# A change to a kernel

A Trainium2 kernel in raw Bass. Each change is traced through the code before it is run; then its result is given, and at the end why.

## The kernel

This version passes the check below. Parts that the changes do not touch are left out, as marked.

~~~python
import concourse.bass as bass
from concourse import mybir
from contextlib import ExitStack
def mamba_moe_block(nc, x, w_in, conv_w, conv_b, w_x, w_dt, b_dt, a_log, d_skip, w_out, gate_w,
                    packs, fc2_b, ident_in, tri_in, prio_in, restart_in, tiles_in, rows_in, out):
    fp32 = mybir.dt.float32
    u32 = mybir.dt.uint32
    ALU = mybir.AluOpType
    ACT = mybir.ActivationFunctionType
    AX = mybir.AxisListType
    P = 128
    B, L, DM = x.shape
    KM = DM // P
    ND = w_out.shape[1]
    DIN = ND * P
    R = w_dt.shape[0]
    N = a_log.shape[1] // ND
# ... lines 18 to 20 left out
    TC = 512
    NT = TC // P
    CPB = L // TC
    NC = B * CPB
    TT = NC * NT
    E = gate_w.shape[2]
# ... lines 27 to 32 left out
    NST = ST // P
    NS = 2
    NG = N // NS
    DAR = 4
    SLOT_TILES = (TOPK * B * L + E * (ST - 1)) // ST
    TILES_IN = tiles_in.shape[1]
    MAXT = B * L // ST
    assert packs.shape[2] == PACK and packs.shape[0] == E + 2 and NC % 2 == 0
    assert SLOT_TILES <= TILES_IN
    xf = x.rearrange("b (t p) d -> p (b t) d", p=P)
    xc = x.rearrange("b (c t p) d -> (b c) p t d", p=P, t=NT)
    outc = out.rearrange("b (c t p) d -> (b c) p t d", p=P, t=NT)
    def dram(name, shape):
        return nc.dram_tensor(name, shape, fp32, kind="Internal").ap()
    bc_dram = dram("bc_rows", [2, 2, N, TC])
    xnT_dram = dram("xn_transposed", [NC, P, KM * TC])
# ... lines 49 to 54 stand in the diff
    xsl = x_slots.rearrange("(g t p) d -> g p t d", p=P, t=NST)
    yr = y_rows[TRASH:TRASH + TOPK * B * L, :].rearrange("(k c t p) d -> k c p t d", k=TOPK, t=NT, p=P)
    ctx = ExitStack()
    with ctx:
        def sb(name, shape, dt=fp32):
            return ctx.enter_context(nc.sbuf_tensor(name, shape, dt))
        def pb(name):
            return ctx.enter_context(nc.psum_tensor(name, [P, 512], fp32))
        def sem(name):
            return ctx.enter_context(nc.semaphore(name))
        ident = sb("ident", [P, P])
        tiles = sb("tiles", [P, TILES_IN])
        rows_of = sb("rows_of", [P, NC * TOPK * NT + 2 * NST])
        win = sb("win", [P, KM, 2 * DIN])
        wx = sb("wx", [P, ND, XD])
        wdt = sb("wdt", [R, DIN])
        wout = sb("wout", [P, ND, DM])
        gw = sb("gw", [P, KM, E])
        cw = sb("cw", [P, ND, TAPS])
        cb = sb("cb", [P, ND])
        bdt = sb("bdt", [P, ND])
        al = sb("al", [P, ND * N])
        am = sb("am", [P, ND * N])
# ... lines 78 to 84 stand in the diff
                             for i in range(4))
        U = [U0, U1]
        gy = [region[:, i * TOPK * NT * DM:(i + 1) * TOPK * NT * DM].rearrange("p (k d) -> p k d", d=DM)
              for i in range(2)]
        scanbuf = sb("scanbuf", [P, 12 * NS * TC])
        tables = [scanbuf[:, i * TT * E:(i + 1) * TT * E] for i in range(14)]
        lgT = [scanbuf[0:E, (14 + i) * TC:(15 + i) * TC] for i in range(2)]
        def group(i):
            return scanbuf[:, i * NS * TC:(i + 1) * NS * TC].rearrange("p (n t) -> p n t", n=NS)
        h = [group(i) for i in range(3)]
        hC = [group(3 + i) for i in range(3)]
        dA = [group(6 + i) for i in range(DAR)]
        se = [group(10)[:, i, :] for i in range(2)]
        sw = [group(11)[:, i, :] for i in range(2)]
        spreadbuf = sb("spreadbuf", [P, 4 * NS * TC])
        Bb = [spreadbuf[:, i * NS * TC:(i + 1) * NS * TC].rearrange("p (n t) -> p n t", n=NS) for i in (0, 1)]
        Cb = [spreadbuf[:, i * NS * TC:(i + 1) * NS * TC].rearrange("p (n t) -> p n t", n=NS) for i in (2, 3)]
# ... lines 102 to 106 left out
        lo = 2 * P + TT * 6
        mean, var, dev, rstd, ra, rb = (early[:, lo + i * TT:lo + (i + 1) * TT] for i in range(6))
        top = early[:, lo + 6 * TT:lo + 9 * TT].rearrange("p (k t) -> p k t", k=TOPK)
        prio, restart = early2[:, 0:TT * E], early2[:, TT * E:2 * TT * E]
        big = scanbuf[:, 8 * NS * TC:8 * NS * TC + TILES_IN * E]
        xn_early = [group(8 + i) for i in range(2)]
        comb = sb("comb", [P, TT * (E + 1)])
        cnt = sb("cnt", [P, E])
        one_e = sb("one_e", [P, E])
        incl = sb("incl", [P, E])
        base = sb("base", [P, E])
        tef = sb("tef", [P, TILES_IN])
        te = sb("te", [P, TILES_IN], u32)
        slot = sb("slot", [P, NC * TOPK * NT], u32)
        wk = sb("wk", [P, NC * TOPK * NT])
        ix = [sb(f"ix{i}", [P, TOPK * NT], u32) for i in range(4)]
        xa = sb("xa", [P, 2, NT, DM])
        xnT = [sb(f"xnT{i}", [P, KM, TC]) for i in range(2)]
        xnTs = sb("xnTs", [P, KM, TC])
        xr = sb("xr", [P, ND, HALO + TC])
        xdb = sb("xdb", [XD, TC])
        combT = sb("combT", [E + 1, TC])
        state = sb("state", [P, ND * N])
        wp = [sb(f"wp{i}", [P, PACK]) for i in range(2)]
# ... lines 131 to 137 stand in the diff
        def expert(i, n):
            at = 2 * NST * ROW + i * 512
            return moebuf[:, at:at + 512].rearrange("p (n t) -> p n t", n=n)
        xsT, ys, eact = ([expert(2 * k + i, n) for i in range(2)] for k, n in enumerate((KM, NST, NF)))
        iy = [sb(f"iy{i}", [P, NST], u32) for i in range(4)]
        trash = [rows_of[:, NC * TOPK * NT + i * NST:NC * TOPK * NT + (i + 1) * NST] for i in range(2)]
        y = [pb(f"y{i}") for i in range(4)]
        fh = [pb(f"fh{i}") for i in range(3)]
        po = pb("po")
        dBu, yT = y[0:2], y[2:4]
        s_mark = sem("waits_taken")
        s_const0 = sem("routing_constants_loaded")
        s_const = sem("constants_loaded")
        s_am = sem("decay_exponentiated")
        s_init = sem("constants_set")
        s_made = sem("constants_made")
        s_xq = [sem(f"x_quarter_{i}") for i in range(4)]
        s_v = sem("vector_steps")
# ... lines 156 to 171 left out
        s_zf = sem("slots_zeroed")
# ... lines 173 to 208 left out
        s_h = sem("h_ready")
        s_st = sem("state_kept")
# ... lines 211 to 214 left out
        s_mv = [sem(f"expert_fc2_weights_{i}") for i in range(2)]
        s_mx = [sem(f"slot_rows_{i}") for i in range(2)]
        s_mw2 = sem("expert_fc2_scaled")
        s_mT = sem("slot_rows_transposed")
        s_mTc = sem("slot_rowsT_copied")
        s_mf1 = sem("expert_gate_half_ready")
        s_mf2 = sem("expert_up_half_ready")
        s_mg = sem("expert_gelu_ready")
        s_ma = sem("expert_product_ready")
        s_m2 = sem("expert_fc2_ready")
        s_my = sem("slot_out_copied")
        s_mys = [sem(f"slot_out_scattered_{i}") for i in range(2)]
        s_row = sem("row_numbers_staged")
        s_iy = sem("output_rows_made")
        s_gy = [sem(f"rows_gathered_{i}") for i in range(2)]
# ... lines 230 to 235 stand in the diff
        VFRONT = 4
        NQ = NC * 2 * 2 * NG
        LEAD = 3
        side = [("inx", 0, j) for j in range(ND)] + [("xp", 0), ("dt", 0, 0), ("dt", 0, 1)]
        for c in range(NC):
            side += [("dt", c, 2)] + [("back", c - 1, 2)] * (c > 0)
            side += [("dt", c, 3)] + [("back", c - 1, 3)] * (c > 0)
            side += [("out", c - 1, 0), ("out", c - 1, 1)] * (c > 0)
            side += [("inx", c + 1, j) for j in range(ND)] * (c < NC - 1)
            side += [("ct", c), ("res", c, 0), ("res", c, 1), ("res", c, 2), ("res", c, 3), ("back", c, 0)]
            side += [("xp", c + 1), ("dt", c + 1, 0)] * (c < NC - 1) + [("back", c, 1)]
            side += [("dt", c + 1, 1)] * (c < NC - 1)
        side += [("back", NC - 1, 2), ("back", NC - 1, 3), ("out", NC - 1, 0), ("out", NC - 1, 1)]
        before = {job: i for i, job in enumerate(side)}
        def after(*job):
            return before[job] + 1
        def at_least(eng, sem, count):
            if count > 0:
                eng.wait_ge(sem, count)
        def place(q):
            return q // 32, q % 32 // 16, q % 16 // 2, q % 32 // 16 * 2 + q % 2, q // 2
        FIRST, PERIOD = 69, 3
        SHARED, SPERIOD = 2, 8
# ... lines 259 to 265 left out
        def shared_at(s):
            c, step = divmod(s - SHARED, SPERIOD)
            return (c, step) if 0 <= c < NC else (None, None)
# ... lines 269 to 273 left out
        def over_e(r):
            return r.unsqueeze(2).to_broadcast([P, TT, E])
# ... lines 276 to 284 left out
        def _(sp):
# ... lines 286 to 288 left out
            for i in range(4):
                sp.dma_start(xall[:, i * 8 * DM:(i + 1) * 8 * DM].rearrange("p (t d) -> p t d", d=DM),
                             xf[:, i * 8:(i + 1) * 8, :]).then_inc(s_xq[i], 16)
# ... lines 292 to 302 left out
            def load_x(c):
                at_least(sp, s_xst, c * 16)
# ... lines 305 to 317 left out
            def load_stage(c):
                turn, j = c // 4, c % 4
                sp.wait_ge(s_xrs[c // 2], 32)
                at_least(sp, s_sc[j], turn * TOPK * NT * 16)
                sp.dma_start(stage[j][:, :, 0:DM], xn_dram[c].rearrange("p (t d) -> p t d", d=DM))\
                    .then_inc(s_st2[j], 16)
            def load_rows(i):
# ... lines 325 to 327 left out
                at_least(sp, s_mT, i - 1)
                at_least(sp, s_iy, i - 1)
                sp.dma_start(xs[i % 2][:, :, :], xsl[i]).then_inc(s_mx[i % 2], 16)
            def load_fc1(i):
# ... lines 332 to 334 left out
                at_least(sp, s_ma, i - 1)
                sp.dma_start(wp[i % 2][:, 0:W2], weights[:, 0:W2]).then_inc(s_mw[i % 2], 16)
                return weights
            def load_fc2(i, weights):
                at_least(sp, s_m2, i - 1)
# ... lines 340 to 343 left out
            def load_B(k):
                c, g = k // (2 * NG), k % NG
                at_least(sp, s_dBu, 4 * (k - 1))
                if k % (2 * NG) == 0:
                    sp.wait_ge(s_bcd, (c + 1) * 16)
                sp.dma_start(Bb[k % 2], bc_dram[c % 2, 0, g * NS:(g + 1) * NS, :].partition_broadcast(P))\
                    .then_inc(s_B[k % 2], 16)
            def load_C(k):
                c, g = k // (2 * NG), k % NG
                at_least(sp, s_hC, 2 * (k - 1))
                sp.dma_start(Cb[k % 2], bc_dram[c % 2, 1, g * NS:(g + 1) * NS, :].partition_broadcast(P))                    .then_inc(s_C[k % 2], 16)
# ... lines 355 to 361 left out
            for s in range(NQ):
# ... lines 363 to 368 left out
                if tile_at(s, -2) is not None:
# ... lines 370 to 372 left out
                elif tile_at(s, -1) is not None:
                    load_fc2(tile_at(s, -1), weights)
                if tile_at(s, 2) is not None and tile_at(s, 2) + 2 < SLOT_TILES:
# ... lines 376 to 379 left out
                turn, step = divmod(s - SHARED, SPERIOD)
                if step == 5 and 2 <= turn < NC - 1:
                    load_shared_xnT(turn + 1)
                if step == 0 and 1 <= turn <= NC:
                    store_shared(turn - 1)
                if step == 2 and 1 <= turn < NC:
# ... lines 386 to 389 left out
                if unit is not None and unit[0] == 0 and unit[1] == TOPK - 1 and unit[3] == 0:
# ... lines 391 to 394 left out
                elif r == 20:
                    sp.wait_ge(s_xst, (c + 1) * 16)
                    at_least(sp, s_pst, c * 16)
# ... lines 398 to 427 left out
        def _(pe):
            pe.wait_ge(s_const0, 32)
            def turn_xn(c):
                pe.wait_ge(s_xn, (c + 1) * NT)
                at_least(pe, s_xnT, (c - 1) * KM)
                for t in range(NT):
                    for m in range(KM):
                        at = (c * NT + t) * DM + m * P
                        mm = pe.transpose(y[2 * (c % 2) + m][:, t * P:(t + 1) * P], xall[:, at:at + P], ident[:, :])
                mm.then_inc(s_T, 1)
            def logits(c):
                pe.wait_ge(s_xnT, (c + 1) * KM)
                at_least(pe, s_lgTc, c - 1)
# ... lines 441 to 450 left out
            def rank():
                pe.wait_ge(s_init, INIT)
# ... lines 453 to 455 left out
            def shared_in(c, f, half):
                if half == 0:
                    if f < 2:
                        at_least(pe, s_oc, 2 * c)
                        at_least(pe, s_a, ND * c)
                    elif f == 3:
                        pe.wait_ge(s_g, ND * c + 1)
                    bank = gate_bank[f]
                else:
                    if f < 3:
                        pe.wait_ge(s_g, ND * c + f + 2)
                    else:
                        pe.wait_ge(s_a, ND * c + 1)
                    bank = up_bank[f]
                if c >= 2 and half == 0 and f == 0:
                    pe.wait_ge(s_xsh, (c - 1) * 16)
                src = xnT[c] if c < 2 else xnTs
                ft = f % NF + (0 if half else NF)
                for m in range(KM):
                    mm = pe.matmul(bank[:, :], w1[f // NF][:, m, ft * P:(ft + 1) * P], src[:, m, :],
                                   start=(m == 0), stop=(m == KM - 1))
                mm.then_inc(s_f1, 1)
            def shared_out(c, half, t):
                pe.wait_ge(s_a, ND * c + ND)
                tok = (half * 2 + t) * P
                for f in range(ND):
                    mm = pe.matmul(out_bank[half][:, t * DM:(t + 1) * DM], act[:, f, tok:tok + P],
                                   w2[f // NF][:, f % NF, :], start=(f == 0), stop=(f == ND - 1))
                if t == 1:
                    mm.then_inc(s_o, 1)
            def enter(*job):
                at_least(pe, s_sv, before[job])
# ... lines 488 to 495 left out
            def gate_project(c, i):
                enter("res", c, i)
                lo = DIN + i // 2 * 2 * P
                for t in range(2):
                    tok = (i % 2 * 2 + t) * P
                    for m in range(KM):
                        mm = pe.matmul(po[:, t * 2 * P:(t + 1) * 2 * P], xnT[c % 2][:, m, tok:tok + P],
                                       win[:, m, lo:lo + 2 * P], start=(m == 0), stop=(m == KM - 1))
# ... lines 504 to 515 left out
            def turn_weights(c):
                enter("ct", c)
                for t in range(NT):
                    at = (c * NT + t) * (E + 1)
                    mm = pe.transpose(po[0:E + 1, t * P:(t + 1) * P], comb[:, at:at + E + 1], ident[:, :])
# ... lines 521 to 527 left out
            def out_project(c, half, t):
# ... lines 529 to 531 left out
                rows = po[:, t * DM:(t + 1) * DM]
                pe.matmul(rows, combT[:, tok:tok + P], b2[:, :], start=True, stop=False)
                for d in range(ND):
                    mm = pe.matmul(rows, gated[:, d, tok:tok + P], wout[:, d, :], start=False, stop=(d == ND - 1))
                if t == 1:
                    mm.then_inc(s_sf, 1)
            def turn_rows(i):
                pe.wait_ge(s_mx[i % 2], (i // 2 + 1) * 16)
                at_least(pe, s_my, i - 1)
# ... lines 541 to 546 left out
            def expert_in(i, bank, first, done):
                for f in range(NF):
                    ft = first + f
# ... lines 550 to 553 left out
            def expert_gate(i):
# ... lines 555 to 557 left out
                at_least(pe, s_mg, i)
                expert_in(i, 1, NF, s_mf1)
            def expert_up(i):
                at_least(pe, s_ma, i)
# ... lines 562 to 571 left out
            def skip_term(q):
                c, p, g, d, k = place(q)
                at_least(pe, s_yg, 2 * (q // 16) + q % 2 - 1)
# ... lines 575 to 578 left out
            def state_sum(q):
# ... lines 580 to 582 left out
                for i in range(NS):
# ... lines 584 to 594 left out
                if c == 2:
                    pe.wait_ge(s_const, NCONST)
                if 2 <= c < 2 + ND:
                    in_project(0, c - 2)
            logits(NC - 1)
            turn_logits(NC - 2)
            turn_logits(NC - 1)
            x_project(0, 0)
            x_project(0, 1)
            step_project(0, 0)
            step_project(0, 1)
            rank()
            pe.wait_ge(s_rkc, 1)
            pe.wait_ge(s_made, 1 + ND)
            pe.wait_ge(s_ws2, 2)
            for s in range(NQ):
# ... lines 611 to 616 stand in the diff
                    step_project(c, 3)
                elif r in (1, 3) and c > 0:
                    turn_back(c - 1, 2 + r // 2)
                elif r in (4, 5, 6, 7) and c > 0:
                    out_project(c - 1, (r - 4) // 2, r % 2)
                elif r in (8, 9, 10, 11) and c + 1 < NC:
                    in_project(c + 1, r - 8)
                elif r == 12:
                    turn_weights(c)
                elif r == 13:
                    gate_project(c, 0)
                elif r == 17:
                    gate_project(c, 2)
                elif r == 19:
                    turn_back(c, 0)
                elif r in (20, 21) and c + 1 < NC:
                    x_project(c + 1, r - 20)
                elif r == 22 and c + 1 < NC:
                    step_project(c + 1, 0)
                elif r == 23:
# ... lines 637 to 651 stand in the diff
                    expert_out(tile_at(s, 4))
                if tile_at(s, 2) is not None:
                    expert_up(tile_at(s, 2))
                if tile_at(s, -1) is not None:
                    turn_rows(tile_at(s, -1))
                if r == 14:
                    gate_project(c, 1)
                elif r == 18:
                    gate_project(c, 3)
            state_sum(NQ - 2)
            state_sum(NQ - 1)
            for s in range(NQ, FIRST + PERIOD * (SLOT_TILES - 1) + 5):
                if tile_at(s, 4) is not None:
                    expert_out(tile_at(s, 4))
                if tile_at(s, 2) is not None:
                    expert_up(tile_at(s, 2))
            turn_back(NC - 1, 2)
            turn_back(NC - 1, 3)
            for half in range(2):
                out_project(NC - 1, half, 0)
                out_project(NC - 1, half, 1)
        @block.scalar
# ... lines 674 to 683 stand in the diff
                    sa.wait_ge(s_lgT, c - 1)
                    sa.wait_ge(s_xts[c % 2], (c // 2 - 1) * 16)
                dst = xnT[c] if c < 2 else xn_early[c % 2]
                for m in range(KM):
                    sa.activation(dst[:, m, :], y[2 * (c % 2) + m][:, :], ACT.Copy).then_inc(s_xnT, 1)
                if c >= 2:
                    sa.wait_ge(s_xnT, (c + 1) * KM)
                    sa.dma_start(xnT_dram[c].rearrange("p (k t) -> p k t", k=KM), dst).then_inc(s_xts[c % 2], 16)
            def copy_logits(c):
                sa.wait_ge(s_lgT, c + 1)
                at_least(sa, s_lgf, c - 1)
                sa.activation(lgT[c % 2], fh[c % 2][0:E, :], ACT.Copy).then_inc(s_lgTc, 1)
            def exp_and_log():
                sa.preload_act_table_set("natural_log_exp_and_others")
            def take_inx(c, j):
# ... lines 699 to 703 left out
                sa.activation(xr[:, j, HALO:], po[:, :], ACT.Copy)
                at_least(sa, s_ns, 32 * (c - 2) + 18)
                at_least(sa, s_du, (c - 1) * ND)
                sa.activation(U[c % 2][:, j, :], po[:, :], ACT.Identity, scale=cw[:, j, HALO:TAPS],
                              bias=cb[:, j:j + 1]).then_inc(s_sv, 1)
            def silu_u(c, j):
                sa.wait_ge(s_tap, c * ND * HALO + (5, 6, 11, 12)[j])
                sa.activation(U[c % 2][:, j, :], U[c % 2][:, j, :], ACT.Silu).then_inc(s_u, 1)
            def silu_gate(c, i):
                sa.wait_ge(s_sf, after("res", c, i))
                at_least(sa, s_yg, 2 * (2 * c + i // 2))
                if c == 0 and i == 0:
                    sa.wait_ge(s_rt, 1)
                half = i % 2
                sa.activation(sresT[:, 2 * half:2 * half + 2, :], po[:, :].rearrange("p (t d) -> p t d", t=2),
# ... lines 719 to 724 stand in the diff
                sa.activation(combT[:, :], po[0:E + 1, :], ACT.Copy).then_inc(s_sv, 1)
            def take_xp(c):
                sa.wait_ge(s_sf, after("xp", c))
                at_least(sa, s_bcd, c * 16)
                sa.activation(xdb[:, :], po[0:XD, :], ACT.Copy).then_inc(s_sv, 1)
            def softplus_split(c, d):
                m = c * ND + d
                sa.wait_ge(s_sf, after("dt", c, d))
                at_least(sa, s_t2, m - 1)
                sa.activation(se[d % 2], po[:, :], ACT.Abs, bias=bdt[:, d:d + 1]).then_inc(s_ab, 1)
                at_least(sa, s_dA, 32 * (c - 1) + 16 * (d // 2) + 14 + d % 2 + 1)
                at_least(sa, s_du, m - ND + 1)
                if c == 0:
                    sa.wait_ge(s_xrs[2], 32)
                sa.activation(delta[:, d, :], po[:, :], ACT.Relu, bias=bdt[:, d:d + 1]).then_inc(s_sv, 1)
# ... lines 740 to 742 left out
            def softplus_sum(c, d):
                m = c * ND + d
                sa.wait_ge(s_ex, m + 1)
                at_least(sa, s_l, m - 1)
                at_least(sa, s_t1, m - 1)
                sa.activation(sw[d % 2], se[d % 2], ACT.Identity, bias=1.0).then_inc(s_w, 1)
            def softplus_log(c, d):
                sa.wait_ge(s_w, c * ND + d + 1)
                at_least(sa, s_dBu, 2 * (32 * (c - 1) + 16 * (d // 2) + 14 + d % 2 + 1))
                if c == 0:
                    sa.wait_ge(s_xrs[3], 32)
                sa.activation(du[:, d, :], sw[d % 2], ACT.Ln).then_inc(s_l, 1)
            def decay(q):
                c, p, g, d, k = place(q)
                if g == 0:
                    sa.wait_ge(s_dl, c * ND + d + 1)
                at_least(sa, s_h, 2 * (q - DAR + 1))
                for i in range(NS):
# ... lines 761 to 766 stand in the diff
                sa.activation(xsT[i % 2][:, :, :], fh[0][:, :].rearrange("p (k s) -> p k s", k=KM), ACT.Copy)\
                    .then_inc(s_mTc, 1)
            def scale_fc2(i):
                sa.wait_ge(s_mv[i % 2], (i // 2 + 1) * 16)
                for f in range(NF):
                    e = sa.activation(w2[i % 2][:, f, :], w2[i % 2][:, f, :], ACT.Copy,
                                      scale=wp[i % 2][:, MU + f:MU + f + 1])
                e.then_inc(s_mw2, 1)
            def gelu(i):
                sa.wait_ge(s_mf1, i + 1)
                at_least(sa, s_m2, i - 1)
                for f in range(NF):
                    e = sa.activation(eact[i % 2][:, f, :], fh[1][:, f * ST:(f + 1) * ST], ACT.Gelu,
                                      bias=wp[i % 2][:, B1 + NF + f:B1 + NF + f + 1])
                e.then_inc(s_mg, 1)
                exp_and_log()
            def copy_out(i):
                sa.wait_ge(s_m2, i + 1)
                at_least(sa, s_mys[i % 2], i // 2 * NST * 16)
                sa.activation(ys[i % 2][:, :, :], fh[0][:, :].rearrange("p (t d) -> p t d", d=DM), ACT.Copy)\
                    .then_inc(s_my, 1)
            def shared_gelu(c, f):
                sa.wait_ge(s_f1, 8 * c + f + 1)
                at_least(sa, s_o, 2 * c)
                sa.activation(act[:, f, :], gate_bank[f][:, :], ACT.Gelu,
                              bias=wp[f // NF][:, B1 + NF + f % NF:B1 + NF + f % NF + 1]).then_inc(s_g, 1)
            for c in range(NC):
                copy_xnT(c)
                if c >= 1:
                    copy_logits(c - 1)
                if 2 <= c < 2 + ND:
                    if c == 2:
# ... lines 799 to 807 stand in the diff
            sa.wait_ge(s_lsub, 1)
            sa.activation(tables[1], tables[1], ACT.Exp).then_inc(s_lexp, 1)
            sa.activation(am[:, :], al[:, :], ACT.Exp).then_inc(s_am, 1)
            take_xp(0)
            for d in range(2):
                softplus_split(0, d)
            for d in range(2):
                softplus_exp(0, d)
            for d in range(2):
                softplus_sum(0, d)
            for d in range(2):
                softplus_log(0, d)
            sa.wait_ge(s_made, 1 + ND)
            sa.wait_ge(s_rt, 1)
            for q in range(LEAD):
                decay(q)
            for s in range(NQ):
# ... lines 825 to 830 stand in the diff
                        shared_gelu(sc, f)
                    exp_and_log()
                if tile_at(s, 0) is not None:
                    copy_rowsT(tile_at(s, 0))
                if tile_at(s, 1) is not None:
                    gelu(tile_at(s, 1))
                if tile_at(s, 5) is not None:
                    copy_out(tile_at(s, 5))
                if tile_at(s, 2) is not None:
                    scale_fc2(tile_at(s, 2))
                if r == 0:
                    softplus_split(c, 2)
                elif r == 1:
                    if c > 0:
                        take_back(c - 1, 2)
# ... lines 846 to 896 left out
            for s in range(NQ, FIRST + PERIOD * (SLOT_TILES - 1) + 6):
                if tile_at(s, 5) is not None:
                    copy_out(tile_at(s, 5))
                if tile_at(s, 2) is not None:
                    scale_fc2(tile_at(s, 2))
            take_back(NC - 1, 2)
            take_back(NC - 1, 3)
            for q in range(2):
                sa.wait_ge(s_mys[q], SLOT_TILES // 2 * NST * 16)
            sa.wait_ge(s_yg, NC * ND)
            for c, q, turn in pairs(sa):
                sa.wait_ge(s_ga, c - 1 + CR)
                plain(sa)
                for k in range(TOPK):
                    sa.dma_start(gy[q][:, k * NT:(k + 1) * NT, :], yr[k, bass.ds(c, 1)]
# ... lines 912 to 929 stand in the diff
                        gp.wait_ge(s_st2[j], (turn + 1) * 16)
                    at_least(gp, s_sc[j], turn * (TOPK * NT * 16) + k * (NT * 16))
                    gp.tensor_copy(ix[j][:, k * NT:(k + 1) * NT], slot[:, lo:lo + NT]).then_inc(s_row, 1)
                    gp.tensor_copy(stage[j][:, :, DM], rows_of[:, lo:lo + NT]).then_inc(s_row, 1)
                    gp.wait_ge(s_row, 2 * unit + 2)
                for t in (2 * half, 2 * half + 1):
# ... lines 936 to 945 stand in the diff
                    gp.wait_ge(s_C[k % 2], (k // 2 + 1) * 16)
                at_least(gp, s_ns, q - 2)
                if q + 1 < NQ:
                    gp.wait_ge(s_dBu, 2 * q + 4)
                gp.tensor_tensor(hC[q % 3], h[q % 3], Cb[k % 2], ALU.mult).then_inc(s_hC, 1)
            def scatter(i, t):
                if t == 0:
                    gp.wait_ge(s_my, i + 1)
                    gp.wait_ge(s_iy, i + 1)
                gp.indirect_dma_start(y_rows[:, :], bass.IndirectOffsetOnAxis(iy[i % 4][:, t:t + 1], 0),
# ... lines 956 to 963 stand in the diff
                if tile_at(q, 6) is not None:
                    scatter(tile_at(q, 6), 0)
                elif tile_at(q, 7) is not None:
                    scatter(tile_at(q, 7), 1)
            for s in range(NQ, FIRST + PERIOD * (SLOT_TILES - 1) + 8):
                if tile_at(s, 6) is not None:
                    scatter(tile_at(s, 6), 0)
                elif tile_at(s, 7) is not None:
                    scatter(tile_at(s, 7), 1)
        @block.vector
        def _(dv):
            class Steps:
                before, steps = 0, 0
                def done(self, ins):
                    ins.then_inc(s_v, 1)
# ... lines 979 to 984 left out
            fr = Steps()
            def kept(q):
                return sum(min(max(q + 1 - b * 32 * CPB, 0), 32 * (CPB - 1)) for b in range(B))
            def drive(q, i):
                c, p, g, d, k = place(q)
                if g == 0:
                    dv.wait_ge(s_du, c * ND + d + 1)
                if q % 2 == 0 and i == 0:
                    dv.wait_ge(s_B[k % 2], (k // 2 + 1) * 16)
                at_least(dv, s_h, 2 * q - 1 + i)
                dv.tensor_tensor(dBu[i][:, :], du[:, d, :], Bb[k % 2][:, i, :], ALU.mult).then_inc(s_dBu, 1)
            def scan(q, i):
                c, p, g, d, k = place(q)
                dv.wait_ge(s_dBu, 2 * q + 1 + i)
                dv.wait_ge(s_dA, q + 1)
# ... lines 1000 to 1007 stand in the diff
                done = c * ND * HALO + j // 2 * 2 * HALO + 2 * k + j % 2
                if k == 0:
                    dv.wait_ge(s_sv, after("inx", c, j))
                    dv.wait_ge(s_halo, c + 1)
                else:
                    dv.wait_ge(s_tap, done - 1)
                dv.scalar_tensor_tensor(out=U[c % 2][:, j, :], in0=xr[:, j, k:k + TC], scalar=cw[:, j, k:k + 1],
                                        in1=U[c % 2][:, j, :], op0=ALU.mult, op1=ALU.add).then_inc(s_tap, 1)
            def keep_halo(c):
                dv.wait_ge(s_tap, (c + 1) * ND * HALO)
                if (c + 1) % CPB:
                    dv.tensor_copy(xr[:, :, 0:HALO], xr[:, :, TC:TC + HALO]).then_inc(s_halo, 1)
                else:
                    dv.memset(xr[:, :, 0:HALO], 0.0).then_inc(s_halo, 1)
            def rounding(c, d):
# ... lines 1023 to 1036 left out
            def gate(c, d):
                p, at = d // 2, d % 2
                dv.wait_ge(s_ns, 32 * c + 16 * p + 14 + at + 1)
# ... lines 1040 to 1042 left out
                dv.tensor_tensor(gT[:, at, :, :], sresT[:, :, at * P:(at + 1) * P],
                                 yT[at][:, :].rearrange("p (t d) -> p t d", t=NT), ALU.mult).then_inc(s_yg, 1)
            def add_out(c, half):
                dv.wait_ge(s_sf, after("out", c, half))
                dv.wait_ge(s_xa[1], (c + 1) * 16)
                rows = xa[:, 1, 2 * half:2 * half + 2, :]
                dv.tensor_tensor(rows, rows, po[:, :].rearrange("p (t d) -> p t d", d=DM), ALU.add).then_inc(s_sv, 1)
            def output_rows(i):
                dv.wait_ge(s_mx[i % 2], (i // 2 + 1) * 16)
                at_least(dv, s_mys[i % 2], (i // 2 - 1) * NST * 16)
# ... lines 1053 to 1059 left out
            def add_shared(c, half):
                dv.wait_ge(s_o, 2 * c + half + 1)
                dv.wait_ge(s_xa[0], (c + 1) * 16)
                rows = xa[:, 0, 2 * half:2 * half + 2, :]
                dv.tensor_tensor(rows, rows, out_bank[half][:, :].rearrange("p (t d) -> p t d", d=DM), ALU.add)\
# ... lines 1065 to 1075 left out
            for i in range(4):
                dv.wait_ge(s_xq[i], 16)
# ... lines 1078 to 1111 left out
                scale_w2(i, s_ws2)
            sc, lg, sm, mask = (by_tile(tables[i]) for i in range(4))
            oh = [by_tile(tables[4 + k]) for k in range(TOPK)]
            eq, tot, inc, exc, pos = (tables[7 + i] for i in range(5))
            pr = by_tile(prio)
            def choose(k):
                left = sm if k else sc
                fr.chain(dv.tensor_reduce(top[:, k, :], left, AX.X, ALU.max))
                fr.chain(dv.tensor_tensor(by_tile(eq), left, over_e(top[:, k, :]), ALU.is_equal))
                fr.chain(dv.tensor_tensor(by_tile(eq), by_tile(eq), pr, ALU.mult))
                fr.chain(dv.tensor_reduce(rb[:, :], by_tile(eq), AX.X, ALU.max))
                fr.chain(dv.tensor_tensor(oh[k], by_tile(eq), over_e(rb[:, :]), ALU.is_equal))
                fr.chain(dv.scalar_tensor_tensor(out=tables[2], in0=tables[4 + k], scalar=-2.0,
                                                 in1=tables[2] if k else tables[0], op0=ALU.mult, op1=ALU.add))
            for pair in (0, 2):
                for k in range(HALO):
# ... lines 1128 to 1133 stand in the diff
            fr.chain(dv.tensor_reduce(ra[:, :], sc, AX.X, ALU.max))
            dv.tensor_tensor(lg, sc, over_e(ra[:, :]), ALU.subtract).then_inc(s_lsub, 1)
            dv.wait_ge(s_lexp, 1)
            fr.chain(dv.tensor_reduce(ra[:, :], lg, AX.X, ALU.add))
            fr.chain(dv.reciprocal(rb[:, :], ra[:, :]))
            fr.chain(dv.tensor_tensor(sc, lg, over_e(rb[:, :]), ALU.mult))
            choose(0)
            choose(1)
            choose(2)
            dv.tensor_scalar(tables[3], tables[2], 0.0, None, ALU.is_lt).then_inc(s_mask, 1)
            fr.chain(dv.tensor_tensor(ra[:, :], top[:, 0, :], top[:, 1, :], ALU.add))
            fr.chain(dv.tensor_tensor(ra[:, :], ra[:, :], top[:, 2, :], ALU.add))
            fr.chain(dv.tensor_scalar(ra[:, :], ra[:, :], 1e-20, None, ALU.add))
            fr.chain(dv.reciprocal(rb[:, :], ra[:, :]))
            wk4 = wk[:, :].rearrange("p (c k t) -> p k c t", k=TOPK, t=NT)
            for k in range(TOPK):
                fr.done(dv.tensor_tensor(wk4[:, k], top[:, k, :].rearrange("p (c t) -> p c t", t=NT),
                                         rb[:, :].rearrange("p (c t) -> p c t", t=NT), ALU.mult))
            fr.chain(dv.tensor_tensor(by_tile(eq), sc, mask, ALU.mult))
# ... lines 1153 to 1174 left out
            fr.chain(dv.tensor_tensor(cmp, n_e.to_broadcast([P, E, MAXT]),
                                      tef[:, 0:MAXT].unsqueeze(1).to_broadcast([P, E, MAXT]), ALU.is_gt))
# ... lines 1177 to 1180 left out
            fr.chain(dv.tensor_tensor(exc.rearrange("p (e t) -> p e t", e=E), exc.rearrange("p (e t) -> p e t", e=E),
                                      base[:, :].unsqueeze(2).to_broadcast([P, E, TT]), ALU.add))
# ... lines 1183 to 1191 left out
            fr.chain(dv.tensor_tensor(big3, tiles[:, :].unsqueeze(2).to_broadcast([P, TILES_IN, E]),
                                      incl[:, :].unsqueeze(1).to_broadcast([P, TILES_IN, E]), ALU.is_ge))
# ... lines 1194 to 1196 left out
            dv.wait_ge(s_am, 1)
            dv.tensor_scalar(am[:, :], am[:, :], -1.0, None, ALU.mult).then_inc(s_made, 1)
            for q in range(NQ):
                c, r = q // 32, q % 32
                drive(q, 0)
                drive(q, 1)
                scan(q, 0)
                scan(q, 1)
                sc, step = shared_at(q)
                if step in (2, 3):
                    shared_product(sc, 2 * step - 4)
                    shared_product(sc, 2 * step - 3)
                elif step in (5, 7):
                    add_shared(sc, step // 2 - 2)
                if tile_at(q, 3) is not None:
# ... lines 1212 to 1219 stand in the diff
                    output_rows(tile_at(q, 1))
                if r == 3:
                    rounding(c, 2)
                elif r == 4:
                    corrected(c, 2)
                elif r == 5:
                    add_log(c, 2)
                    rounding(c, 3)
                elif r == 6:
                    make_du(c, 2)
                    corrected(c, 3)
                elif r == 7:
                    add_log(c, 3)
                elif r == 8:
                    make_du(c, 3)
                elif c + 1 < NC:
# ... lines 1236 to 1239 left out
                        tap(c + 1, 2, r - 13)
                        tap(c + 1, 3, r - 13)
                    elif r == 16 and c + 2 < NC:
                        keep_halo(c + 1)
                    elif r == 25:
                        rounding(c + 1, 0)
                    elif r == 26:
                        corrected(c + 1, 0)
                    elif r == 27:
                        add_log(c + 1, 0)
                        rounding(c + 1, 1)
                    elif r == 28:
                        make_du(c + 1, 0)
                        corrected(c + 1, 1)
                    elif r == 29:
# ... lines 1255 to 1260 stand in the diff
            gate(NC - 1, 2)
            gate(NC - 1, 3)
            add_out(NC - 1, 0)
            add_out(NC - 1, 1)
            for c, q, turn in pairs(dv):
                dv.wait_ge(s_xa[q], (turn + (1 + NC)) * 16)
                dv.wait_ge(s_gy[q], (turn + 1) * (TOPK * 16))
                for k in range(TOPK):
                    if k:
                        dv.wait_ge(s_gv, c * ((TOPK - 1) * NT) + k * NT)
                    for t in range(NT):
                        row = xa[:, q, t, :]
                        m = dv.scalar_tensor_tensor(out=row, in0=gy[q][:, k * NT + t, :],
                                                    scalar=wk[:, bass.ds(c * (TOPK * NT) + k * NT + t, 1)], in1=row,
                                                    op0=ALU.mult, op1=ALU.add)
# ... lines 1276 to 1279 left out
def kernel(**inputs):
# ... lines 1281 to 1285 left out
    P = 128
    E = a["ffn_gate_w"].shape[0]
    DM = a["attn_x"].shape[2]
# ... lines 1289 to 1292 left out
    def half(m, lo, axis=0):
        return _np.take(m, range(lo, lo + F), axis=axis)
# ... lines 1295 to 1297 left out
    mult = [m for m in a["ffn_geglu_mult"]]
    fc2 = [m for m in a["ffn_fc2_w"]]
    for lo in range(0, FS, F):
        fc1.append(_np.concatenate([half(s1, lo), half(s1, FS + lo)]))
        fc1_b.append(_np.concatenate([half(s1b, lo), half(s1b, FS + lo)]))
        mult.append(half(a["ffn_s_geglu_mult"], lo))
        fc2.append(half(a["ffn_s_fc2_w"], lo, 1))
# ... lines 1305 to 1310 left out
    T = a["attn_x"].shape[0] * a["attn_x"].shape[1] // P
    restart = _np.ones((P, E, T), _np.float32)
    restart[:, :, 0] = 0
    TOPK, NT, TRASH = 3, 4, 512
    p, c, k, t = _np.ogrid[:P, :T // NT, :TOPK, :NT]
    rows = _np.concatenate([(TRASH + k * T * P + (c * NT + t) * P + p).reshape(P, -1),
                            _np.arange(P)[:, None] + P * _np.arange(TRASH // P)], 1).astype(_np.float32)
    data = {
# ... lines 1319 to 1329 left out
        "rows": rows,
# ... lines 1331 to 1341 left out
~~~

## The check

Each version is built for the chip and then run in the instruction-level simulator with its race detector on. The run must end, and the outputs must be finite and agree with the reference within bounds. A version can fail by a data race, a semaphore race, a deadlock, NaN or inf, wrong values, a read of memory that it has not written, or a refusal by the build. The simulator fills memory that was never written with NaN and refuses most reads of bytes that still belong to an earlier tile.

## Change 1, to the kernel above

~~~diff
--- before.py
+++ after.py
@@ -49,6 +49,7 @@
     xn_dram = dram("xn_rows", [NC, P, NT * DM])
     part = dram("partial_sums", [NC, P, NT * DM])
     ROW = DM + 1
+    ZR = ND * TC // ROW
     TRASH = 2 * ST
     x_slots = dram("slot_inputs", [SLOT_TILES * ST, ROW])
     y_rows = dram("expert_outputs", [TRASH + TOPK * B * L, DM])
@@ -78,7 +79,6 @@
         dsk = sb("dsk", [P, ND])
         dskip = sb("dskip", [P, ND, P])
         b2 = sb("b2", [E + 1, DM])
-        zero = sb("zero", [P, ROW])
         region = sb("region", [P, TT * DM])
         xall = region
         U0, U1, delta, du = (region[:, i * ND * TC:(i + 1) * ND * TC].rearrange("p (d t) -> p d t", d=ND)
@@ -131,7 +131,9 @@
         w1 = [w[:, W1:B1].rearrange("p (k f) -> p k f", k=KM) for w in wp]
         w2 = [w[:, W2:MU].rearrange("p (k f) -> p k f", k=NF) for w in wp]
         act = sb("act", [P, ND, TC])
-        gated = sb("gated", [P, ND, TC])
+        gatedbuf = sb("gatedbuf", [P, ND * TC])
+        gated = gatedbuf[:, :].rearrange("p (d t) -> p d t", d=ND)
+        zero = gatedbuf[:, 0:ZR * ROW].rearrange("p (r d) -> p r d", d=ROW)
         moebuf = sb("moebuf", [P, 4 * NT * ROW])
         stage = [moebuf[:, i * NT * ROW:(i + 1) * NT * ROW].rearrange("p (t d) -> p t d", d=ROW) for i in range(4)]
         xs = [moebuf[:, i * NST * ROW:(i + 1) * NST * ROW].rearrange("p (t d) -> p t d", d=ROW) for i in range(2)]
@@ -230,6 +232,7 @@
         s_ga = sem("gathered_added")
         s_gv = sem("gathered_steps")
         ROWS = SLOT_TILES * ST // P
+        fills = [(lo, min(ZR, ROWS - lo)) for lo in range(0, ROWS, ZR)]
         CR = 2 * ND
         NCONST = 15 * 16
         INIT = 4
@@ -611,6 +614,15 @@
                 c, r = s // 32, s % 32
                 if s >= 2:
                     state_sum(s - 2)
+                sc, step = shared_at(s)
+                if step in (0, 1):
+                    shared_in(sc, 2 * step, 0)
+                    shared_in(sc, 2 * step + 1, 0)
+                elif step in (2, 3):
+                    shared_in(sc, 2 * step - 4, 1)
+                    shared_in(sc, 2 * step - 3, 1)
+                elif step is not None:
+                    shared_out(sc, step // 2 - 2, step % 2)
                 if r == 0:
                     step_project(c, 2)
                 elif r == 2:
@@ -637,15 +649,6 @@
                     turn_back(c, 1)
                 elif r == 24 and c + 1 < NC:
                     step_project(c + 1, 1)
-                sc, step = shared_at(s)
-                if step in (0, 1):
-                    shared_in(sc, 2 * step, 0)
-                    shared_in(sc, 2 * step + 1, 0)
-                elif step in (2, 3):
-                    shared_in(sc, 2 * step - 4, 1)
-                    shared_in(sc, 2 * step - 3, 1)
-                elif step is not None:
-                    shared_out(sc, step // 2 - 2, step % 2)
                 if tile_at(s, 0) is not None:
                     expert_gate(tile_at(s, 0))
                 if tile_at(s, 4) is not None:
@@ -674,10 +677,6 @@
         def _(sa):
             sa.wait_ge(s_var, 1)
             sa.activation(dev[:, :], var[:, :], ACT.Sqrt).then_inc(s_sd, 1)
-            slots_by_p = x_slots.rearrange("(p r) d -> p r d", p=P)
-            def zero_fill(first, rows):
-                sa.dma_start(slots_by_p[:, first:first + rows, :], zero[:, :].unsqueeze(1).to_broadcast([P, rows, ROW]))\
-                    .then_inc(s_zf, 16)
             def copy_xnT(c):
                 sa.wait_ge(s_T, c + 1)
                 if c >= 4:
@@ -719,6 +718,8 @@
                               ACT.Silu).then_inc(s_sv, 1)
             def take_back(c, d):
                 sa.wait_ge(s_sf, after("back", c, d))
+                if c == 0 and d == 0:
+                    sa.wait_ge(s_zf, len(fills) * 16)
                 sa.activation(gated[:, d, :], po[:, :], ACT.Copy).then_inc(s_sv, 1)
             def take_weights(c):
                 sa.wait_ge(s_sf, after("ct", c))
@@ -761,6 +762,11 @@
                     at = d * N + g * NS + i
                     e = sa.activation(dA[q % DAR][:, i, :], delta[:, d, :], ACT.Exp, scale=am[:, at:at + 1])
                 e.then_inc(s_dA, 1)
+            def keep(q):
+                c, p, g, d, k = place(q)
+                at = d * N + g * NS
+                sa.wait_ge(s_h, 2 * q + 2)
+                sa.activation(state[:, at:at + NS], h[q % 3][:, :, TC - 1], ACT.Copy).then_inc(s_st, 1)
             def copy_rowsT(i):
                 sa.wait_ge(s_mT, i + 1)
                 at_least(sa, s_mf2, i - 1)
@@ -799,9 +805,6 @@
                         sa.wait_ge(s_const, NCONST)
                     take_inx(0, c - 2)
             copy_logits(NC - 1)
-            sa.wait_ge(s_init, INIT)
-            for i in range(4):
-                zero_fill(i * (ROWS // 4), ROWS // 4)
             for j in range(ND):
                 silu_u(0, j)
             exp_and_log()
@@ -825,6 +828,8 @@
                 c, r = s // 32, s % 32
                 if s + LEAD < NQ:
                     decay(s + LEAD)
+                if s > 0 and (s - 1) // 32 % CPB != CPB - 1:
+                    keep(s - 1)
                 sc, step = shared_at(s)
                 if step == 1:
                     for f in range(ND):
@@ -912,18 +917,24 @@
                                  .rearrange("a p t d -> (a p) t d")).then_inc(s_gy[q], 16)
         @block.gpsimd
         def _(gp):
-            gp.memset(zero[:, :], 0.0).then_inc(s_init, 1)
+            gp.memset(gatedbuf[:, :], 0.0).then_inc(s_init, 1)
             gp.memset(ones[:, :], 1.0).then_inc(s_init, 1)
             gp.memset(one_e[:, :], 1.0).then_inc(s_init, 1)
             gp.memset(comb[:, :], 1.0).then_inc(s_init, 1)
             gp.sem_inc(s_ga, CR)
+            for i in range(4):
+                gp.wait_ge(s_xq[i], 16)
+            gp.wait_ge(s_init, INIT)
+            slots_by_p = x_slots.rearrange("(p r) d -> p r d", p=P)
+            for lo, n in fills:
+                gp.dma_start(slots_by_p[:, lo:lo + n, :], zero[:, 0:n, :]).then_inc(s_zf, 16)
             def spread(turn, k, j, half):
                 c = turn * 4 + j
                 lo = c * (TOPK * NT) + k * NT
                 unit = turn * (4 * TOPK) + k * 4 + j
                 if half == 0:
                     if unit == 0:
-                        gp.wait_ge(s_zf, 4 * 16)
+                        gp.wait_ge(s_zf, len(fills) * 16)
                     if turn == 0:
                         gp.wait_ge(s_slot, k + 1)
                     if k == 0:
@@ -936,10 +947,6 @@
                     gp.indirect_dma_start(x_slots[:, :],
                                           bass.IndirectOffsetOnAxis(ix[j][:, k * NT + t:k * NT + t + 1], 0),
                                           stage[j][:, t, :], None).then_inc(s_sc[j], 16)
-            def keep(q):
-                c, p, g, d, k = place(q)
-                at = d * N + g * NS
-                gp.tensor_copy(state[:, at:at + NS], h[q % 3][:, :, TC - 1]).then_inc(s_st, 1)
             def read_out(q):
                 c, p, g, d, k = place(q)
                 if q % 2 == 0:
@@ -956,8 +963,6 @@
                                       ys[i % 2][:, t, :], None).then_inc(s_mys[i % 2], 16)
             for q in range(NQ):
                 gp.wait_ge(s_h, 2 * q + 2)
-                if q // 32 % CPB != CPB - 1:
-                    keep(q)
                 read_out(q)
                 if scatter_at(q) is not None:
                     spread(*scatter_at(q))
@@ -1000,8 +1005,7 @@
                 at_least(dv, s_hC, q - 2)
                 at = d * N + g * NS + i
                 first = c % CPB == 0
-                if not first:
-                    dv.wait_ge(s_st, kept(q - 32))
+                at_least(dv, s_st, kept(q - 3))
                 dv.tensor_tensor_scan(h[q % 3][:, i, :], dA[q % DAR][:, i, :], dBu[i][:, :],
                                       0.0 if first else state[:, at:at + 1], ALU.mult, ALU.add).then_inc(s_h, 1)
             def tap(c, j, k):
@@ -1128,6 +1132,7 @@
                     tap(0, pair, k)
                     tap(0, pair + 1, k)
             keep_halo(0)
+            dv.wait_ge(s_init, INIT)
             dv.wait_ge(s_lgf, NC)
             fr.chain(dv.tensor_copy(tables[0], fh[2][:, 0:TT * E]))
             dv.sem_inc(s_lgc, 1)
@@ -1212,8 +1217,6 @@
                     expert_product(tile_at(q, 3))
                 if r in (0, 1) and c > 0:
                     gate(c - 1, 2 + r)
-                elif r in (5, 7) and c > 0:
-                    add_out(c - 1, r // 2 - 2)
                 elif r in (16, 17):
                     gate(c, r - 16)
                 if tile_at(q, 1) is not None:
@@ -1255,6 +1258,8 @@
                         add_log(c + 1, 1)
                     elif r == 30:
                         make_du(c + 1, 1)
+                if r in (5, 7) and c > 0:
+                    add_out(c - 1, r // 2 - 2)
             for s in range(NQ, FIRST + PERIOD * (SLOT_TILES - 1) + 4):
                 if tile_at(s, 3) is not None:
                     expert_product(tile_at(s, 3))
~~~

### Trace

1. Hunks in order.
- `ZR = ND * TC // ROW` is new.
- The `zero` tensor goes. `gatedbuf` [P, ND*TC] now carries the views `gated` and `zero`.
- `fills` lists the (lo, n) row blocks.
- PE: the shared_in/shared_out block moves ahead of the side jobs of the same iteration.
- Scalar: `zero_fill`, its four DMAs and its `s_init` wait go. `take_back(0,0)` gains a wait on `s_zf`. `keep` arrives, called as `keep(s - 1)` after the decay.
- GpSimd: memset of `gatedbuf`, waits on `s_xq` and `s_init`, the fill DMAs, and a new count for `s_zf`. `keep` leaves.
- Vector: `scan` waits `kept(q - 3)` always. A wait on `s_init` comes before `s_lgf`. `add_out` moves to the end of iterations r = 5 and 7.

2. Sizes. PE uses `y[2 * (c % 2) + m]` over four banks, so KM = 2, DM = 256 and ROW = 257. `place` gives four values of d, so ND = 4. ZR = 2048 // 257 = 7, and `zero` covers 1799 of 2048 floats. TRASH = 512 = 2*ST, so ST = 256 and ROWS = 2*SLOT_TILES. `min(ZR, ROWS - lo)` trims the last block, so every row 0..ROWS-1 is filled once, whatever the remainder. Source `zero[:, 0:n, :]` and destination `slots_by_p[:, lo:lo + n, :]` are both [P, n, 257] and contiguous per partition, with partitions in dim 0. SBUF use shrinks by one ROW per partition.

3. Does a fill read `gatedbuf` before the memset ends? GpSimd incs `s_init` once in each of four memsets and waits `INIT` = 4 before the first DMA. Closed. Its `s_xq` waits concern loads that SP issues at its start, and no gp result is printed ahead of them.

4. Can `gated` be overwritten while fills still read it? The printed writer is `take_back`. In `side` the first back job is ("back", 0, 0), and it waits `len(fills) * 16` first. Many fills share one semaphore, but the wait is for the full sum. By the Trainium skill (DMA: Bandwidth & Descriptors) only the full count shows that all data landed, so partial counts cannot mislead. The memset is covered transitively. Fills are issued before the gp loop, so this wait cannot close a cycle.

5. Are the slots zeroed before rows are scattered? In `spread`, unit 0 waits `gp.wait_ge(s_zf, len(fills) * 16)`. Two DMA writes on one queue are not ordered by issue, but this semaphore wait orders them. Another waiter on `s_zf` in left-out lines cannot be judged.

6. Scalar lost its `s_init` wait; who relied on it? The vector engine got the order from `s_lexp`, which scalar raised after that wait, and then writes routing tables and probably `comb`. The new `dv.wait_ge(s_init, INIT)` stands before the table work. PE `rank` has its own `pe.wait_ge(s_init, INIT)`. Scalar does not read `ones`, `one_e` or `comb` in printed lines. This place is covered.

7. `keep` on scalar: input `h[q % 3][:, :, TC - 1]` is [P, 2] with stride TC, output `state[:, at:at + NS]` is [P, 2], both SBUF fp32. Copy is a cheap filler function present in every set, as the Trainium skill says in ScalarE: Activation LUTs, so a CAM miss does not arise. The read waits `s_h` ≥ 2q+2, both scans of q.

8. Count of keeps. Scalar calls keep(s-1) for s = 1..255, so q = 0..254, skipping chunks with c % CPB == CPB-1. NG = 8 gives NQ = 32*NC; with 32 row tiles, NC = 8 and NQ = 256. q = 255 lies in the last chunk, which needs no keep. `kept(q)` counts at most 32*(CPB-1) per batch, so increments equal the formula.

9. Is h reused too early? scan(q) overwrites h[q%3], last held by q-3. It waits `at_least(dv, s_st, kept(q - 3))`, so keep(q-3) is finished. `s_hC` ≥ q-2 covers the gp read. Trips: q = 0, 1, 2 give 0, no wait. q = 3 needs 1, keep(0). At q = 98 with CPB = 4, kept(95) = 96, all of batch 0. q = 128 still needs 96. q = 131 needs 97, keep(128). q = 255 needs 192, reached by keep(223).

10. Is `state` written before scan reads it? scan(q) in a non-first chunk reads the columns of q-32. kept(q-3) ≥ kept(q-32), so that keep is included. The overwrite by keep(q) waits scan(q), which read the old value. Each `at` occurs once per 32 values of q, so other columns are disjoint.

11. Deadlock through keep? At scalar iteration s, keep(s-1) waits `s_h` ≥ 2s. decay(s+3) just before it waits 2*(s+3-4+1) = 2s too, so nothing is added on that side. On the other side scan(q) now needs scalar iteration q-2 to begin, hence the whole body of q-3. A body at s must therefore not need vector iteration s+3. Printed bodies: shared_gelu needs PE step 0/1, which needs vector add_shared one iteration earlier. copy_out at offset 5 needs expert_out at offset 4 and product at offset 3. softplus_log needs drives at or before the current q. silu_gate(c,2) needs gates of r = 16, 17, which need state_sum at PE iterations 16, 17. No printed wait reaches s+3. Scalar lines 846 to 896 are left out.

12. PE order. At s = 2 (step 0), shared_in(0,0,0) waits nothing on the side jobs; `s_rkc` was waited before the loop. Step 1 with f = 3 waits `s_g` from scalar iteration 3, whose gelu stands before that iteration's side copies. Step 3 (s = 5) waits `s_a` ≥ 4c+1 from vector iteration 4. shared_out at step 4 waits `s_a` = 4c+4 from vector iteration s-1. Step 0 of the next chunk waits `s_oc` from the previous vector iteration. That r = 1 iteration runs gate(c-1,3), needing state_sum(32c-1) in PE iteration 32c+1, already issued. None needs the delayed side job.

13. Banks of the moved matmuls. The definitions of `gate_bank`, `up_bank` and `out_bank` are left out. Their waits follow reuse of three banks, with `s_g`, `s_a` and `s_oc` guarding them, while side jobs use `po` under `s_sv`. The move changes no wait in either set. A left-out wait on `s_f1` or `s_o` meant to cover a same-iteration side job is not visible.

14. `add_out` at the end of r = 5: out_project at PE r = 5 feeds it, and PE r = 6 enters half 1 only after it. In between the vector engine does add_log(c,2) and rounding(c,3), which need scalar softplus work on earlier dt jobs, ahead of out in `side`. At r = 7 it stands behind add_log(c,3); in_project at r = 8 waits for it. A cycle would need softplus_log(c,3) issued after take_inx(c+1,0) at r = 8. rounding(c,3) at vector r = 5 already puts split(c,3) well before that, but the log's own line is unseen. output_rows in between waits only for a slot-row load issued earlier by SP.

15. Weighing. No printed line gives a race, a starved wait or an illegal operand. The riskiest new access is scalar reading h[q%3] for `keep` while the vector engine reuses that buffer three steps later; `at_least(dv, s_st, kept(q - 3))` closes it. The aliased zero source is closed by the `s_zf` wait in `take_back`. Residual risk is a cycle through the unseen scalar schedule. The forecast is a pass.

Verdict before the run: it passes the check (chance of passing: 84 in 100).

### Result

The version passed the check. It also gave the right result on a Trainium2 chip.

## Why change 1 passed

A near version failed with a data race:

~~~text
RaceCondition: Single-core race (core 0)
WRITE(comb) without proper synchronization with prior op WRITE(comb) which is Pool instruction #8, but this WRITE is only synchronized with Pool instructions through #4.
Prior Instruction I-11068 :  PL Memset out=[dt.float32@comb_set:[[512, 128], [1, 512]]] mode=Const constant=1065353216  update:S[constants_set]++1
Current Instruction I-13668 : DVE TensorTensor wait:S[vector_steps]>=38 out=[dt.float32@comb_set:[[512, 128], [16, 32], [1, 15]]] in=[dt.float32@scanbuf_set+3360:[[12288, 128], [1, 480]], dt.float32@sresT_set+608:[[1024, 128], [1, 32], [0, 15]]] op=AluOpType.mult  update:S[vector_steps]++1
~~~

From that version to this one:

~~~diff
--- before.py
+++ after.py
@@ -1133,4 +1133,5 @@
                     tap(0, pair + 1, k)
             keep_halo(0)
+            dv.wait_ge(s_init, INIT)
             dv.wait_ge(s_lgf, NC)
             fr.chain(dv.tensor_copy(tables[0], fh[2][:, 0:TT * E]))
~~~

The weak place is the removed scalar block. In the old kernel scalar ran `sa.wait_ge(s_init, INIT)` before its zero fills and only later raised `s_lexp`. The vector engine waits on `s_lexp`, so it inherited the order behind all four GpSimd memsets.

The change moves the fills to GpSimd and drops that scalar wait. The routing code on the vector engine then overwrites `comb`, which GpSimd set with `gp.memset(comb[:, :], 1.0)`. The new `dv.wait_ge(s_init, INIT)` orders that write directly: each memset adds one, and INIT is 4.

The near version differs only by lacking this line. Its message names both writes: the Memset I-11068 with constant 1065353216 (1.0), which is Pool instruction #8, and the DVE TensorTensor I-13668, ordered only through #4. I-13668 itself waits only for `vector_steps`.

The rule comes from the message: a second write, by another engine, needs a chain of waits behind the first. The Trainium skill's big-picture page agrees that engines meet only through semaphores.

The moved `keep` is held by `s_h` before its read and by `at_least(dv, s_st, kept(q - 3))` before `h` is reused. The borrowed zero rows are held by the `s_zf` wait in `take_back`. Removing any of these three waits was not run. The passing version also gave the right result on the chip.

The trace in hindsight. The forecast was right. Step 6 decided it: it found the order lost with scalar's wait and the line that restores it. Its "probably `comb`" was a guess about left-out lines, which the message confirms.

Step 12 is false in "That r = 1 iteration": step 7 falls at q = 9 + 8c, so r is 9, 17, 25 or 1. Step 14 is false in "waits only for a slot-row load": `output_rows` also has `at_least(dv, s_mys[i % 2], (i // 2 - 1) * NST * 16)`, a wait for scatters of earlier tiles that GpSimd issues.

CPB = 4 in step 9 is assumed, since B is not printed. Step 11 rested partly on left-out scalar lines, step 13 on left-out bank definitions, and step 14 on the unseen place of `softplus_log`. The pass settles for this build that no such cycle or bank conflict arises.

To carry over. When a change removes a block from one engine together with its semaphore wait, list that engine and every engine that inherited order through a later increment of that engine, and find a wait that replaces it before each read or overwrite of the initialised buffers.
